# A change to a kernel

A Trainium2 kernel in Tile for eight cores. Each change is traced through the code before it is run; then its result is given, and at the end why.

## The inputs

From the reference program:

~~~python
kernel_name = 'mk_adaln_d1_jaxref_r4_da528c'
~~~

The reference program's inputs, by name, type and shape, before any split over the cores:

~~~text
L0_attn_x: bfloat16 [32, 512, 256]
L0_attn_decay_logit: bfloat16 [256]
L0_attn_W: bfloat16 [256, 256]
L0_attn_b: bfloat16 [256]
L0_attn_conv_w: bfloat16 [256, 1, 5]
L0_attn_conv_b: bfloat16 [256]
L0_ffn_Wp1: bfloat16 [256, 128]
L0_ffn_bp1: bfloat16 [128]
L0_ffn_Wp2: bfloat16 [128, 8]
L0_ffn_bp2: bfloat16 [8]
L0_ffn_W1: bfloat16 [8, 256, 512]
L0_ffn_b1: bfloat16 [8, 512]
L0_ffn_W2: bfloat16 [8, 512, 256]
L0_ffn_b2: bfloat16 [8, 256]
L0_ffn_Wo: bfloat16 [256, 256]
L0_ffn_bo: bfloat16 [256]
L0_c: bfloat16 [32, 256]
L0_wmod: bfloat16 [256, 1536]
~~~

## The kernel

This version passes the check below. Lines that stand in the diff are not repeated here, as marked.

~~~python
from concourse import bass, mybir
from concourse.libnrt import (
    PhysicalAddress,
    get_dma_mask_from_physical,
    logical_to_physical_core_id,
)
from concourse.masks import make_identity
BF = mybir.dt.bfloat16
F32 = mybir.dt.float32
U32 = mybir.dt.uint32
ACT = mybir.ActivationFunctionType
ALU = mybir.AluOpType
ET = mybir.EngineType
ALL8 = ("core_a", "core_b", "hbm")
NB = 4
T = 512
D = 256
E = 8
F = 512
EPS = 1e-5
def input_shard_spec():
    return {
        "L0_attn_x": (ALL8, None, None),
        "L0_c": (ALL8, None),
        "L0_ffn_W2": (ALL8, None, None),
    }
class Kernel:
    def __init__(self, tc, ins, outs, pools):
        self.tc, self.nc, self.ins, self.out = tc, tc.nc, ins, outs[0]
        self.cst, self.wrk, self.sml, self.pst, self.psx, self.psf, self.pso = pools
        self.t = [dict() for _ in range(NB)]
    def loads(self):
        nc, cst, ins = self.nc, self.cst, self.ins
        x = ins["L0_attn_x"]
        self.recv = cst.tile([128, NB, 7, 4, D], BF, name="recv")
# ... lines 36 to 45 stand in the diff
        self.wo = cst.tile([128, 2, D], BF, name="wo")
        self.cw = cst.tile([128, 2, 5], BF, name="cw")
        self.w1 = cst.tile([128, 2, E, F], BF, name="w1")
# ... lines 49 to 167 stand in the diff
                nc.tensor.transpose(pw[:, k, e], self.w[:, e, k * 128:(k + 1) * 128], self.ident[:])
        nc.scalar.activation(self.wT[:], pw[:].rearrange("p k e c -> p k (e c)"), ACT.Copy)
# ... lines 170 to 247 stand in the diff
        nc.gpsimd.memset(h[:, :, 0:2], 0.0)
        nc.gpsimd.memset(h[:, :, T + 2:T + 4], 0.0)
        pts = []
        for k in range(2):
            pt = self.pst.tile([128, 4, 128], BF, name="pt")
            for j in range(4):
                nc.tensor.transpose(pt[:, j], t["z1"][:, j, k * 128:(k + 1) * 128], self.ident[:])
            pts.append(pt)
        for k in range(2):
            nc.scalar.activation(h[:, k, 2:T + 2], pts[k][:].rearrange("p a b -> p (a b)"), ACT.Identity,
                                 bias=self.hbi[:, k, b:b + 1], scale=self.hsc[:, k, b:b + 1])
# ... lines 259 to 274 stand in the diff
                                     self.dg[:, k * 5 + tap],
                                     start=(q == 0 and k == 0 and tap == 0), stop=False,
                                     skip_group_check=True)
    def wmm(self, b, half):
# ... lines 279 to 284 stand in the diff
    def x1(self, b, half):
        nc, t = self.nc, self.t[b]
        if half == 0:
# ... lines 288 to 320 stand in the diff
        pts = []
        for k in range(2):
            pt = self.pst.tile([128, 4, 128], BF, name="pt")
            for j in range(4):
                nc.tensor.transpose(pt[:, j], t["z2"][:, j, k * 128:(k + 1) * 128], self.ident[:])
# ... lines 326 to 332 stand in the diff
        for k in range(2):
            nc.tensor.matmul(pl[:], self.wp1[:, k], t["h2"][:, k, T - 1:T], start=(k == 0), stop=(k == 1))
        t["gl"] = gl = self.sml.tile([128, 1], BF, name="gl")
# ... lines 336 to 358 stand in the diff
    def w2s(self, b):
        nc, t = self.nc, self.t[b]
# ... lines 361 to 404 stand in the diff
            rpa = PhysicalAddress.from_phys(root, node_id=arm.node_id_4)
            me = int(arm) % 128
            for i, (sem, lo, hi) in enumerate(parts):
                if rank == 0:
                    if i == 0:
                        cc.wait_entry_barrier(synchronizes=[recv[:]])
                    total = 0
# ... lines 412 to 425 stand in the diff
        tc.sbuf_pool(name="wrk", bufs=2) as wrk,
        tc.sbuf_pool(name="sml", bufs=4) as sml,
        tc.psum_pool(name="pst", bufs=2) as pst,
        tc.psum_pool(name="psx", bufs=2) as psx,
        tc.psum_pool(name="psf", bufs=2) as psf,
# ... lines 431 to 524 stand in the diff
~~~

## The check

Each version is built for the chip and then run in the instruction-level simulator with its race detector on. The run must end, and the outputs must be finite and agree with the reference within bounds. A version can fail by a data race, a semaphore race, a deadlock, NaN or inf, wrong values, a read of memory that it has not written, or a refusal by the build. The simulator fills memory that was never written with NaN and refuses most reads of bytes that still belong to an earlier tile. Tile gives a tile its slot at its first write; tiles of one tag take their slots in the order in which the code first writes them, while other ready work may be reordered; a deadlock over slots is found when the kernel is built.

## Change 1, to the kernel above

~~~diff
--- before.py
+++ after.py
@@ -36,10 +36,10 @@
         self.w2o_all = cst.tile([128, E, 4, D], BF, name="w2o_all")
         self.w2o_mine = cst.tile([128, 4, D], BF, name="w2o_mine")
         self.x = [cst.tile([128, 4, D], BF, name=f"x{b}") for b in range(NB)]
-        self.xp = [cst.tile([128, 4, D], BF, name=f"xp{b}") for b in range(NB)]
-        self.sma = cst.tile([5, D], BF, name="sma")
-        self.smb = cst.tile([11, D], BF, name="smb")
+        self.sma = cst.tile([7, D], BF, name="sma")
         self.b1r = cst.tile([E, F], BF, name="b1r")
+        self.b2r = cst.tile([E, D], BF, name="b2r")
+        self.bor = cst.tile([E, D], BF, name="bor")
         self.wmod = cst.tile([128, 2, 6 * D], BF, name="wmod")
         self.w = cst.tile([128, 2, D], BF, name="w")
         self.w2 = cst.tile([128, 4, D], BF, name="w2")
@@ -49,119 +49,139 @@
         self.wp1 = cst.tile([128, 2, 128], BF, name="wp1")
         self.wp2 = cst.tile([128, E], BF, name="wp2")
         self.bp1 = cst.tile([128, 1], BF, name="bp1")
-        self.bp2 = cst.tile([128, E], BF, name="bp2")
+        self.bp2 = cst.tile([1, E], BF, name="bp2")
+        self.ident = cst.tile([128, 128], BF, name="ident")
+        self.mhalf = cst.tile([128, 4], F32, name="mhalf")
         def row(ap, n=1):
             return ap.rearrange("(o f) -> o f", o=1).broadcast_to([n, ap.shape[0]])
         def xload(b, lo, hi):
             nc.sync.dma_start(out=self.x[b][:, lo:hi],
                               in_=x[b, lo * 128:hi * 128].rearrange("(j p) c -> p j c", p=128))
-        make_identity_tile = cst.tile([128, 128], BF, name="ident")
-        self.ident = make_identity_tile
+        nc.vector.memset(self.mhalf[:], -0.5)
+        warm = cst.tile([128, 1], F32, name="warm")
+        nc.scalar.activation(warm[:], self.mhalf[:, 0:1], ACT.Gelu)
+        nc.sync.dma_start(out=self.sma[0:NB], in_=ins["L0_c"][:, :])
         xload(0, 0, 2)
-        nc.scalar.dma_start(out=self.sma[0:NB], in_=ins["L0_c"][:, :])
-        nc.scalar.dma_start(out=self.sma[NB:NB + 1], in_=row(ins["L0_attn_decay_logit"]))
+        nc.sync.dma_start(out=self.sma[NB:NB + 1], in_=row(ins["L0_attn_decay_logit"]))
+        xload(0, 2, 4)
         nc.scalar.dma_start(out=self.cw[:], in_=ins["L0_attn_conv_w"].rearrange("(k p) o t -> p k (o t)", p=128))
-        xload(0, 2, 4)
+        make_identity(nc, self.ident[:])
+        nc.gpsimd.dma_start(out=self.sma[5:6], in_=row(ins["L0_attn_b"]))
+        nc.gpsimd.dma_start(out=self.sma[6:7], in_=row(ins["L0_attn_conv_b"]))
         wm = ins["L0_wmod"].rearrange("(k p) n -> p k n", p=128)
         nc.sync.dma_start(out=self.wmod[:, :, 0:3 * D], in_=wm[:, :, 0:3 * D])
+        nc.sync.dma_start(out=self.w[:], in_=ins["L0_attn_W"].rearrange("(k p) n -> p k n", p=128))
         nc.sync.dma_start(out=self.wmod[:, :, 3 * D:], in_=wm[:, :, 3 * D:])
-        nc.sync.dma_start(out=self.w[:], in_=ins["L0_attn_W"].rearrange("(k p) n -> p k n", p=128))
+        xload(1, 0, 4)
         nc.sync.dma_start(out=self.w2[:], in_=ins["L0_ffn_W2"][0].rearrange("(k p) n -> p k n", p=128))
         nc.sync.dma_start(out=self.wo[:], in_=ins["L0_ffn_Wo"].rearrange("(k p) n -> p k n", p=128))
-        xload(1, 0, 4)
-        make_identity(nc, self.ident[:])
-        nc.gpsimd.dma_start(out=self.smb[0:1], in_=row(ins["L0_attn_b"]))
-        nc.gpsimd.dma_start(out=self.smb[1:2], in_=row(ins["L0_attn_conv_b"]))
-        nc.gpsimd.dma_start(out=self.smb[2:3], in_=row(ins["L0_ffn_bo"]))
-        nc.gpsimd.dma_start(out=self.smb[3:11], in_=ins["L0_ffn_b2"][:, :])
         nc.sync.dma_start(out=self.wp1[:], in_=ins["L0_ffn_Wp1"].rearrange("(k p) n -> p k n", p=128))
         nc.sync.dma_start(out=self.wp2[:], in_=ins["L0_ffn_Wp2"][:, :])
         nc.sync.dma_start(out=self.b1r[:], in_=ins["L0_ffn_b1"][:, :])
+        nc.sync.dma_start(out=self.b2r[:], in_=ins["L0_ffn_b2"][:, :])
+        nc.sync.dma_start(out=self.bor[:], in_=row(ins["L0_ffn_bo"], E))
         nc.sync.dma_start(out=self.bp1[:], in_=ins["L0_ffn_bp1"].rearrange("(p o) -> p o", o=1))
-        nc.sync.dma_start(out=self.bp2[:], in_=row(ins["L0_ffn_bp2"], 128))
+        nc.sync.dma_start(out=self.bp2[:], in_=row(ins["L0_ffn_bp2"]))
+        xload(2, 0, 4)
         W1 = ins["L0_ffn_W1"]
         for k in range(2):
             nc.sync.dma_start(out=self.w1[:, k], in_=W1[:, k * 128:(k + 1) * 128, :].rearrange("e p f -> p e f"))
-        xload(2, 0, 4)
         xload(3, 0, 4)
-    def consts(self):
-        nc, cst = self.nc, self.cst
-        self.mhalf = cst.tile([128, 4], F32, name="mhalf")
-        nc.vector.memset(self.mhalf[:], -0.5)
-        warm = cst.tile([128, 1], F32, name="warm")
-        nc.scalar.activation(warm[:], self.mhalf[:, 0:1], ACT.Gelu)
-    def mod_setup(self):
+    def mod_in(self):
         nc, cst = self.nc, self.cst
         pt = self.pst.tile([128, 2, 8], BF, name="pt")
         for k in range(2):
-            nc.tensor.transpose(pt[:, k, 0:5], self.sma[:, k * 128:(k + 1) * 128], self.ident[0:5, 0:5])
-        ct = cst.tile([128, 2, 5], F32, name="ct")
-        th = cst.tile([128, 2, 5], F32, name="th")
+            nc.tensor.transpose(pt[:, k, 0:5], self.sma[0:5, k * 128:(k + 1) * 128], self.ident[0:5, 0:5])
+        self.ct = ct = cst.tile([128, 2, 5], F32, name="ct")
+        self.th = th = cst.tile([128, 2, 5], F32, name="th")
         nc.scalar.activation(th[:], pt[:, :, 0:5], ACT.Tanh, scale=0.5)
-        nc.vector.tensor_copy(ct[:], pt[:, :, 0:5])
-        sg = cst.tile([128, 2, 5], F32, name="sg")
-        nc.vector.tensor_scalar(sg[:], th[:], 0.5, 0.5, ALU.mult, ALU.add)
+        self.a = sg = cst.tile([128, 2, 5], F32, name="sg")
         self.scT = cst.tile([128, 2, NB], BF, name="scT")
-        nc.vector.tensor_tensor(self.scT[:], sg[:, :, 0:NB], ct[:, :, 0:NB], ALU.mult)
-        self.a = sg
         self.oma = cst.tile([128, 2], F32, name="oma")
-        nc.vector.tensor_scalar(self.oma[:], th[:, :, NB], -0.5, 0.5, ALU.mult, ALU.add)
-        psm = self.psf.tile([128, 6, 2, NB], F32, name="pf")
-        for m in (0, 1, 2, 3, 4, 5):
+        return [
+            lambda: nc.vector.tensor_copy(ct[:], pt[:, :, 0:5]),
+            lambda: nc.vector.tensor_scalar(sg[:], th[:], 0.5, 0.5, ALU.mult, ALU.add),
+            lambda: nc.vector.tensor_tensor(self.scT[:], sg[:, :, 0:NB], ct[:, :, 0:NB], ALU.mult),
+            lambda: nc.vector.tensor_scalar(self.oma[:], th[:, :, NB], -0.5, 0.5, ALU.mult, ALU.add),
+        ]
+    def mods(self, g):
+        nc, cst = self.nc, self.cst
+        psm = self.psf.tile([128, 3, 2, NB], F32, name="pf")
+        for i in range(3):
             for blk in range(2):
                 for k in range(2):
-                    nc.tensor.matmul(
-                        psm[:, m, blk], self.wmod[:, k, m * D + blk * 128:m * D + blk * 128 + 128],
-                        self.scT[:, k], start=(k == 0), stop=(k == 1))
-        md = cst.tile([128, 6, 2, NB], F32, name="md")
-        nc.vector.tensor_copy(md[:], psm[:])
-        g3 = md[:, 2:6:3]
-        ab = cst.tile([128, 2, 2, NB], F32, name="ab")
-        s2 = cst.tile([128, 2, 2, NB], F32, name="s2")
-        gg = cst.tile([128, 2, 2, NB], F32, name="gg")
-        for i, m in enumerate((2, 5)):
-            nc.vector.scalar_tensor_tensor(ab[:, i], md[:, m], -1.0, md[:, m], ALU.mult, ALU.max)
-            nc.vector.tensor_scalar(s2[:, i], md[:, m], 0.0, 2.0, ALU.is_ge, ALU.mult)
-        nc.vector.tensor_scalar(ab[:], ab[:], 0.25, None, ALU.max)
-        nc.vector.scalar_tensor_tensor(gg[:], s2[:], -1.0, ab[:], ALU.add, ALU.mult)
-        self.md, self.ga, self.gb = md, gg[:, 0], gg[:, 1]
-        self.hsc = cst.tile([128, 2, NB], F32, name="hsc")
-        self.hbi = cst.tile([128, 2, NB], F32, name="hbi")
-        self.h2sc = cst.tile([128, 2, NB], F32, name="h2sc")
+                    c0 = (3 * g + i) * D + blk * 128
+                    nc.tensor.matmul(psm[:, i, blk], self.wmod[:, k, c0:c0 + 128], self.scT[:, k],
+                                     start=(k == 0), stop=(k == 1))
+        md = cst.tile([128, 3, 2, NB], F32, name=f"md{g}")
+        ab = cst.tile([128, 2, NB], F32, name=f"ab{g}")
+        s2 = cst.tile([128, 2, NB], F32, name=f"s2{g}")
+        gg = cst.tile([128, 2, NB], F32, name=f"gg{g}")
+        sc = cst.tile([128, 2, NB], F32, name=f"sc{g}")
+        bi = cst.tile([128, 2, NB], F32, name=f"bi{g}")
+        v = nc.vector
+        if g == 0:
+            self.ga, self.hsc, self.hbi = gg, sc, bi
+            tail = [
+                lambda: v.scalar_tensor_tensor(sc[:], md[:, 1], 1.0, gg[:], ALU.add, ALU.mult),
+                lambda: v.tensor_tensor(bi[:], md[:, 0], gg[:], ALU.mult),
+            ]
+        else:
+            self.gb, self.h2sc, self.h2bi = gg, sc, md[:, 0]
+            tail = [lambda: v.tensor_scalar(sc[:], md[:, 1], 1.0, None, ALU.add)]
+        return [
+            lambda: v.tensor_copy(md[:], psm[:]),
+            lambda: v.scalar_tensor_tensor(ab[:], md[:, 2], -1.0, md[:, 2], ALU.mult, ALU.max),
+            lambda: v.tensor_scalar(s2[:], md[:, 2], 0.0, 2.0, ALU.is_ge, ALU.mult),
+            lambda: v.tensor_scalar(ab[:], ab[:], 0.25, None, ALU.max),
+            lambda: v.scalar_tensor_tensor(gg[:], s2[:], -1.0, ab[:], ALU.add, ALU.mult),
+        ] + tail
+    def iga_setup(self):
+        nc, cst = self.nc, self.cst
         self.iga = cst.tile([128, 2, NB], F32, name="iga")
-        nc.vector.scalar_tensor_tensor(self.hsc[:], md[:, 1], 1.0, self.ga, ALU.add, ALU.mult)
-        nc.vector.tensor_tensor(self.hbi[:], md[:, 0], self.ga, ALU.mult)
-    def mod_setup2(self):
-        nc, cst = self.nc, self.cst
-        md = self.md
-        nc.vector.reciprocal(self.iga[:], self.ga)
-        nc.vector.tensor_tensor(self.iga[:], self.iga[:], self.oma[:].unsqueeze(2).broadcast_to([128, 2, NB]), ALU.mult)
-        nc.vector.tensor_scalar(self.h2sc[:], md[:, 4], 1.0, None, ALU.add)
-        self.rowv = cst.tile([128, 3, 2, NB], BF, name="rowv")
-        nc.vector.tensor_copy(self.rowv[:, 0], self.ga)
-        nc.vector.tensor_scalar(self.rowv[:, 1], self.gb, 0.3, None, ALU.mult)
-        pt = self.pst.tile([128, 2, 12], BF, name="pt")
-        for k in range(2):
-            nc.tensor.transpose(pt[:, k, 0:11], self.smb[:, k * 128:(k + 1) * 128], self.ident[0:11, 0:11])
-        self.sbT = cst.tile([128, 2, 11], F32, name="sbT")
-        nc.vector.tensor_copy(self.sbT[:], pt[:, :, 0:11])
-        bs = cst.tile([128, 2], F32, name="bs")
-        nc.vector.tensor_tensor(bs[:], self.sbT[:, :, 0], self.sbT[:, :, 1], ALU.add)
-        nc.vector.tensor_tensor(self.rowv[:, 2], self.ga, bs[:].unsqueeze(2).broadcast_to([128, 2, NB]), ALU.mult)
-    def rows(self, b):
+        self.rowv = cst.tile([128, 2, 2, NB], BF, name="rowv")
+        return [
+            lambda: nc.vector.reciprocal(self.iga[:], self.ga[:]),
+            lambda: nc.vector.tensor_copy(self.rowv[:, 0], self.ga[:]),
+            lambda: nc.vector.tensor_tensor(self.iga[:], self.iga[:],
+                                            self.oma[:].unsqueeze(2).broadcast_to([128, 2, NB]), ALU.mult),
+        ]
+    def attn_bias(self):
+        nc, cst = self.nc, self.cst
+        pt = self.pst.tile([128, 2, 8], BF, name="pt")
+        for k in range(2):
+            nc.tensor.transpose(pt[:, k, 0:7], self.sma[:, k * 128:(k + 1) * 128], self.ident[0:7, 0:7])
+        bs = cst.tile([128, 2, 2], F32, name="bs")
+        bt = cst.tile([128, 2], F32, name="bt")
+        gbc = cst.tile([128, 2, NB], BF, name="gbc")
+        nc.vector.tensor_copy(bs[:], pt[:, :, 5:7])
+        nc.vector.tensor_tensor(bt[:], bs[:, :, 0], bs[:, :, 1], ALU.add)
+        nc.vector.tensor_tensor(gbc[:], self.ga[:], bt[:].unsqueeze(2).broadcast_to([128, 2, NB]), ALU.mult)
+        pr = self.pst.tile([NB, 2, 128], BF, name="pt")
+        for k in range(2):
+            nc.tensor.transpose(pr[:, k], gbc[:, k], self.ident[:])
+        self.abias = cst.tile([NB, D], BF, name="abias")
+        nc.vector.tensor_copy(self.abias[:], pr[:].rearrange("p k c -> p (k c)"))
+    def onehots(self):
+        nc, cst = self.nc, self.cst
+        self.oneh = cst.tile([E, E, 128], BF, name="oneh")
+        nc.gpsimd.tensor_copy(self.oneh[:], self.ident[0:E, 0:E].unsqueeze(2).broadcast_to([E, E, 128]))
+    def rows(self, v):
         nc = self.nc
-        self.t[b]["rbc"] = r = self.cst.tile([128, 3, D], BF, name=f"rbc{b}")
-        for lo, hi in ((0, 2), (2, 3)):
+        r = self.cst.tile([128, NB, D], BF, name=f"rbc{v}")
+        for h in range(2):
             ps = self.psf.tile([128, 2, D], F32, name="pf")
-            for v in range(lo, hi):
+            for q in range(2):
                 for k in range(2):
-                    nc.tensor.matmul(ps[:, v - lo, k * 128:(k + 1) * 128],
+                    b = 2 * h + q
+                    nc.tensor.matmul(ps[:, q, k * 128:(k + 1) * 128],
                                      self.rowv[:, v, k, b:b + 1].broadcast_to([128, 128]), self.ident[:],
                                      start=True, stop=True)
-            nc.scalar.activation(r[:, lo:hi], ps[:, 0:hi - lo], ACT.Copy)
+            nc.scalar.activation(r[:, 2 * h:2 * h + 2], ps[:], ACT.Copy)
+        return r
     def wt_setup(self):
         nc, cst = self.nc, self.cst
-        self.wT = cst.tile([128, 2, D], F32, name="wT")
+        self.wT = cst.tile([128, 2, D], BF, name="wT")
         pw = self.pst.tile([128, 2, 2, 128], BF, name="pt")
         for k in range(2):
             for e in range(2):
@@ -170,78 +190,80 @@
     def dg_setup(self):
         nc, cst = self.nc, self.cst
         self.dg = cst.tile([128, 10, 128], BF, name="dg")
-        nc.gpsimd.tensor_tensor(
-            self.dg[:], self.ident[:].unsqueeze(1).broadcast_to([128, 10, 128]),
-            self.cw[:].rearrange("p k t -> p (k t)").unsqueeze(2).broadcast_to([128, 10, 128]), ALU.mult)
+        cwf = cst.tile([128, 10], F32, name="cwf")
+        nc.gpsimd.tensor_copy(cwf[:], self.cw[:].rearrange("p k t -> p (k t)"))
+        for i in range(5):
+            nc.scalar.activation(self.dg[:, i], self.ident[:], ACT.Copy, scale=cwf[:, i:i + 1])
+        return [lambda i=i: nc.vector.tensor_scalar(self.dg[:, i], self.ident[:], cwf[:, i:i + 1], None, ALU.mult)
+                for i in range(5, 10)]
     def wga(self, b):
         nc = self.nc
-        t = self.t[b]
-        t["wga"] = wg = self.wrk.tile([128, 2, D], BF, name="wga")
-        for k in range(2):
-            nc.vector.scalar_tensor_tensor(wg[:, k], self.wT[:, k], self.iga[:, k, b:b + 1], t["rbc"][:, 0],
-                                           ALU.mult, ALU.mult)
-    def xprime(self, b):
-        self.nc.gpsimd.tensor_tensor(
-            self.xp[b][:], self.x[b][:], self.t[b]["rbc"][:, 2:3].broadcast_to([128, 4, D]), ALU.add)
-    def fold(self):
-        nc, cst = self.nc, self.cst
-        w2T = cst.tile([128, 2, F], BF, name="w2T")
+        wt = self.cst.tile([128, 2, D], F32, name=f"wgt{b}", tag="wgt")
+        self.t[b]["wga"] = wg = self.cst.tile([128, 2, D], BF, name=f"wga{b}")
+        nc.gpsimd.tensor_tensor(wt[:], self.wT[:], self.iga[:, :, b:b + 1].broadcast_to([128, 2, D]), ALU.mult)
+        nc.gpsimd.tensor_tensor(wg[:], wt[:], self.rga[:, b:b + 1, :].broadcast_to([128, 2, D]), ALU.mult)
+    def dgb_setup(self):
+        nc = self.nc
+        self.dgb = self.cst.tile([128, NB, 2, 128], BF, name="dgb")
+        nc.gpsimd.tensor_tensor(
+            self.dgb[:].rearrange("p b k c -> p (b k) c"),
+            self.ident[:].unsqueeze(1).broadcast_to([128, NB * 2, 128]),
+            self.gbT[:].rearrange("p b k -> p (b k)").unsqueeze(2).broadcast_to([128, NB * 2, 128]), ALU.mult)
+    def fold_t(self):
+        nc, cst = self.nc, self.cst
+        self.w2T = w2T = cst.tile([128, 2, F], BF, name="w2T")
         for k in range(2):
             pw = self.pst.tile([128, 4, 128], BF, name="pt")
             for m in range(4):
                 nc.tensor.transpose(pw[:, m], self.w2[:, m, k * 128:(k + 1) * 128], self.ident[:])
             nc.scalar.activation(w2T[:, k], pw[:].rearrange("p a b -> p (a b)"), ACT.Copy)
+    def fold_m(self):
+        nc = self.nc
         for h in range(2):
             pw = self.pso.tile([128, 2, D], F32, name="po")
             for q in range(2):
                 m = 2 * h + q
                 for k in range(2):
-                    nc.tensor.matmul(pw[:, q], w2T[:, k, m * 128:(m + 1) * 128], self.wo[:, k],
+                    nc.tensor.matmul(pw[:, q], self.w2T[:, k, m * 128:(m + 1) * 128], self.wo[:, k],
                                      start=(k == 0), stop=(k == 1))
             nc.scalar.activation(self.w2o_mine[:, 2 * h:2 * h + 2], pw[:], ACT.Copy)
     def bias_setup(self):
         nc, cst = self.nc, self.cst
-        self.seltab = cst.tile([128, 6, E], F32, name="seltab")
-        pb = self.pst.tile([128, 4, E], BF, name="pt")
+        pb = self.pst.tile([128, 6, E], BF, name="pt")
         for m in range(4):
             nc.tensor.transpose(pb[:, m], self.b1r[:, m * 128:(m + 1) * 128], self.ident[0:E, 0:E])
-        nc.vector.tensor_copy(self.seltab[:, 0:4], pb[:])
+        for k in range(2):
+            nc.tensor.transpose(pb[:, 4 + k], self.b2r[:, k * 128:(k + 1) * 128], self.ident[0:E, 0:E])
+        self.b1T = cst.tile([128, 4, E], F32, name="b1T")
+        nc.vector.tensor_copy(self.b1T[:], pb[:, 0:4])
         b2T = cst.tile([128, 2, E], BF, name="b2T")
-        nc.vector.tensor_copy(b2T[:], self.sbT[:, :, 3:11])
-        pd = self.pso.tile([128, 2, E], F32, name="po")
-        for o in range(2):
-            for k in range(2):
-                nc.tensor.matmul(pd[:, o], self.wo[:, k, o * 128:(o + 1) * 128], b2T[:, k],
-                                 start=(k == 0), stop=(k == 1))
-        for o in range(2):
-            nc.vector.tensor_scalar(self.seltab[:, 4 + o], pd[:, o], self.sbT[:, o, 2:3], 0.3, ALU.add, ALU.mult)
+        nc.vector.tensor_copy(b2T[:], pb[:, 4:6])
+        pd = self.pso.tile([E, D], F32, name="po")
+        for k in range(2):
+            nc.tensor.matmul(pd[:], b2T[:, k], self.wo[:, k], start=(k == 0), stop=(k == 1))
+        dl = cst.tile([E, D], BF, name="dl")
+        nc.vector.tensor_tensor(dl[:], pd[:], self.bor[:], ALU.add)
+        self.dlg = cst.tile([E, NB, D], BF, name="dlg")
+        nc.vector.tensor_tensor(self.dlg[:], self.rgb[0:E], dl[:].unsqueeze(1).broadcast_to([E, NB, D]), ALU.mult)
         self.bp1f = cst.tile([128, 1], F32, name="bp1f")
         nc.vector.tensor_copy(self.bp1f[:], self.bp1[:])
-        self.bp2f = cst.tile([128, E], F32, name="bp2f")
-        nc.vector.tensor_copy(self.bp2f[:], self.bp2[:])
-        self.iota = cst.tile([128, E], F32, name="iota")
-        for e in range(E):
-            nc.vector.memset(self.iota[:, e:e + 1], float(e))
-    def ln1_stats(self, b, js=range(4)):
-        nc, t = self.nc, self.t[b]
-        if "mv1" not in t:
-            t["st1"] = self.sml.tile([128, 4, 6], F32, name="st1")
-            t["mv1"] = self.sml.tile([128, 4, 2], F32, name="mv1")
-            t["ve1"] = self.sml.tile([128, 4], F32, name="ve1")
-            t["rs1"] = self.sml.tile([128, 4], F32, name="rs1")
-        for j in js:
-            nc.vector.bn_stats(t["st1"][:, j], self.x[b][:, j])
-            nc.vector.bn_aggr(t["mv1"][:, j], t["st1"][:, j])
-        lo, hi = js[0], js[-1] + 1
-        nc.vector.tensor_scalar(t["ve1"][:, lo:hi], t["mv1"][:, lo:hi, 1], EPS, None, ALU.add)
-        nc.gpsimd.tensor_tensor(t["rs1"][:, lo:hi], t["ve1"][:, lo:hi], self.mhalf[:, lo:hi], ALU.pow)
-    def z1(self, b, js=range(4)):
-        nc, t = self.nc, self.t[b]
-        if "z1" not in t:
-            t["z1"] = self.wrk.tile([128, 4, D], BF, name="z1")
-        for j in js:
-            nc.vector.tensor_scalar(t["z1"][:, j], self.x[b][:, j], t["mv1"][:, j, 0:1], t["rs1"][:, j:j + 1],
-                                    ALU.subtract, ALU.mult)
+    def ln1_stats(self, b):
+        nc, t = self.nc, self.t[b]
+        st = self.sml.tile([128, 4, 6], F32, name="st1")
+        t["mv1"] = mv = self.sml.tile([128, 4, 2], F32, name="mv1")
+        ve = self.sml.tile([128, 4], F32, name="ve1")
+        t["rs1"] = rs = self.sml.tile([128, 4], F32, name="rs1")
+        def last():
+            nc.vector.tensor_scalar(ve[:], mv[:, :, 1], EPS, None, ALU.add)
+            nc.gpsimd.tensor_tensor(rs[:], ve[:], self.mhalf[:], ALU.pow)
+        return ([lambda j=j: nc.vector.bn_stats(st[:, j], self.x[b][:, j]) for j in range(4)]
+                + [lambda j=j: nc.vector.bn_aggr(mv[:, j], st[:, j]) for j in range(4)] + [last])
+    def z1(self, b):
+        nc, t = self.nc, self.t[b]
+        t["z1"] = z = self.wrk.tile([128, 4, D], BF, name="z1")
+        return [lambda j=j: nc.vector.tensor_scalar(z[:, j], self.x[b][:, j], t["mv1"][:, j, 0:1],
+                                                    t["rs1"][:, j:j + 1], ALU.subtract, ALU.mult)
+                for j in range(4)]
     def tr1(self, b):
         nc, t = self.nc, self.t[b]
         t["h"] = h = self.wrk.tile([128, 2, T + 4], BF, name="h")
@@ -259,16 +281,16 @@
     def scan(self, b):
         nc, t = self.nc, self.t[b]
         t["s"] = s = self.wrk.tile([128, 2, T], BF, name="s")
-        for k in range(2):
-            nc.vector.tensor_tensor_scan(s[:, k], self.a[:, k, NB:NB + 1].broadcast_to([128, T]),
-                                         t["h"][:, k, 2:T + 2], 0.0, ALU.mult, ALU.add)
+        return [lambda k=k: nc.vector.tensor_tensor_scan(
+            s[:, k], self.a[:, k, NB:NB + 1].broadcast_to([128, T]), t["h"][:, k, 2:T + 2], 0.0, ALU.mult, ALU.add)
+            for k in range(2)]
     def conv(self, b, half):
         nc, t = self.nc, self.t[b]
         px = self.psx.tile([128, 2, D], F32, name="px")
         t[f"px{half}"] = px
-        for q in range(2):
-            j = 2 * half + q
-            for k in range(2):
+        for k in range(2):
+            for q in range(2):
+                j = 2 * half + q
                 for tap in range(5):
                     nc.tensor.matmul(px[:, q, k * 128:(k + 1) * 128],
                                      t["h"][:, k, j * 128 + tap:j * 128 + tap + 128],
@@ -279,6 +301,8 @@
         nc, t = self.nc, self.t[b]
         for q in range(2):
             j = 2 * half + q
+            nc.tensor.matmul(t[f"px{half}"][:, q], self.oneh[0:NB, b, :], self.abias[:],
+                             start=False, stop=False, skip_group_check=True)
             for k in range(2):
                 nc.tensor.matmul(t[f"px{half}"][:, q], t["s"][:, k, j * 128:(j + 1) * 128], t["wga"][:, k],
                                  start=False, stop=(k == 1), skip_group_check=True)
@@ -288,33 +312,33 @@
             t["x1"] = self.wrk.tile([128, 4, D], BF, name="x1")
             t["sm2"] = self.sml.tile([128, 4], F32, name="sm2")
             t["sq2"] = self.sml.tile([128, 4], F32, name="sq2")
-        for q in range(2):
-            j = 2 * half + q
-            nc.vector.scalar_tensor_tensor(t["x1"][:, j], t[f"px{half}"][:, q], 1.0, self.xp[b][:, j],
+        def one(j, q):
+            nc.vector.scalar_tensor_tensor(t["x1"][:, j], t[f"px{half}"][:, q], 1.0, self.x[b][:, j],
                                            ALU.mult, ALU.add, accum_out=t["sm2"][:, j:j + 1])
-    def sq(self, b, half):
-        nc, t = self.nc, self.t[b]
-        for q in range(2):
-            j = 2 * half + q
             scr = self.wrk.tile([128, D], BF, name="scr")
             nc.scalar.activation(scr[:], t["x1"][:, j], ACT.Square, accum_out=t["sq2"][:, j:j + 1])
+        return [lambda q=q: one(2 * half + q, q) for q in range(2)]
     def ln2(self, b):
         nc, t = self.nc, self.t[b]
         t["mu2"] = mu = self.sml.tile([128, 4], F32, name="mu2")
         m2 = self.sml.tile([128, 4], F32, name="m2")
         ve = self.sml.tile([128, 4], F32, name="ve2")
         t["rs2"] = rs = self.sml.tile([128, 4], F32, name="rs2")
-        nc.vector.tensor_scalar(mu[:], t["sm2"][:], 1.0 / D, None, ALU.mult)
-        nc.vector.tensor_tensor(m2[:], mu[:], mu[:], ALU.mult)
-        nc.vector.scalar_tensor_tensor(ve[:], t["sq2"][:], 1.0 / D, m2[:], ALU.mult, ALU.subtract)
-        nc.vector.tensor_scalar(ve[:], ve[:], 0.0, EPS, ALU.max, ALU.add)
-        nc.gpsimd.tensor_tensor(rs[:], ve[:], self.mhalf[:], ALU.pow)
+        def last():
+            nc.vector.tensor_scalar(ve[:], ve[:], 0.0, EPS, ALU.max, ALU.add)
+            nc.gpsimd.tensor_tensor(rs[:], ve[:], self.mhalf[:], ALU.pow)
+        return [
+            lambda: nc.vector.tensor_scalar(mu[:], t["sm2"][:], 1.0 / D, None, ALU.mult),
+            lambda: nc.vector.tensor_tensor(m2[:], mu[:], mu[:], ALU.mult),
+            lambda: nc.vector.scalar_tensor_tensor(ve[:], t["sq2"][:], 1.0 / D, m2[:], ALU.mult, ALU.subtract),
+            last,
+        ]
     def z2(self, b):
         nc, t = self.nc, self.t[b]
         t["z2"] = z = self.wrk.tile([128, 4, D], BF, name="z2")
-        for j in range(4):
-            nc.vector.tensor_scalar(z[:, j], t["x1"][:, j], t["mu2"][:, j:j + 1], t["rs2"][:, j:j + 1],
-                                    ALU.subtract, ALU.mult)
+        return [lambda j=j: nc.vector.tensor_scalar(z[:, j], t["x1"][:, j], t["mu2"][:, j:j + 1],
+                                                    t["rs2"][:, j:j + 1], ALU.subtract, ALU.mult)
+                for j in range(4)]
     def tr2(self, b):
         nc, t = self.nc, self.t[b]
         t["h2"] = h2 = self.wrk.tile([128, 2, T], BF, name="h2")
@@ -326,7 +350,7 @@
             pts.append(pt)
         for k in range(2):
             nc.scalar.activation(h2[:, k], pts[k][:].rearrange("p a b -> p (a b)"), ACT.Identity,
-                                 bias=self.md[:, 3, k, b:b + 1], scale=self.h2sc[:, k, b:b + 1])
+                                 bias=self.h2bi[:, k, b:b + 1], scale=self.h2sc[:, k, b:b + 1])
     def r1(self, b):
         nc, t = self.nc, self.t[b]
         pl = self.pso.tile([128, 1], F32, name="po")
@@ -336,23 +360,16 @@
         nc.scalar.activation(gl[:], pl[:], ACT.Gelu, bias=self.bp1f[:])
     def r2(self, b):
         nc, t = self.nc, self.t[b]
-        pg = self.pso.tile([128, E], F32, name="po")
-        nc.tensor.matmul(pg[:], t["gl"][:].broadcast_to([128, 128]), self.wp2[:], start=True, stop=True)
-        lg = self.sml.tile([128, E], F32, name="lg")
-        nc.vector.tensor_tensor(lg[:], pg[:], self.bp2f[:], ALU.add)
-        mx = self.sml.tile([128, 8], F32, name="mx")
-        t["ix"] = ix = self.sml.tile([128, 8], U32, name="ix")
-        nc.vector.max_with_indices(mx[:], ix[:], lg[:])
-        ixf = self.sml.tile([128, 1], F32, name="ixf")
-        nc.vector.tensor_copy(ixf[:], ix[:, 0:1])
-        oh = self.sml.tile([128, E], F32, name="oh")
-        nc.vector.tensor_scalar(oh[:], self.iota[:], ixf[:], None, ALU.is_equal)
-        pr = self.sml.tile([128, 6, E], F32, name="pr")
-        nc.vector.tensor_tensor(pr[:], self.seltab[:], oh[:].unsqueeze(1).broadcast_to([128, 6, E]), ALU.mult)
-        t["sel"] = sel = self.sml.tile([128, 6], F32, name="sel")
-        nc.vector.tensor_reduce(sel[:], pr[:], mybir.AxisListType.X, ALU.add)
-        t["rbi"] = rbi = self.sml.tile([128, 2], F32, name="rbi")
-        nc.vector.tensor_tensor(rbi[:], sel[:, 4:6], self.gb[:, :, b], ALU.mult)
+        pg = self.pso.tile([1, E], F32, name="po")
+        nc.tensor.matmul(pg[:], t["gl"][:], self.wp2[:], start=True, stop=True)
+        lg = self.sml.tile([1, E], F32, name="lg")
+        mx = self.sml.tile([1, 8], F32, name="mx")
+        t["ix"] = ix = self.sml.tile([1, 8], U32, name="ix")
+        return [
+            lambda: nc.vector.tensor_tensor(lg[:], pg[:], self.bp2[:], ALU.add),
+            lambda: nc.vector.max(mx[:], lg[:]),
+            lambda: nc.vector.max_index(ix[:], mx[:], lg[:]),
+        ]
     def load_sel(self, b, engine):
         return self.nc.values_load(self.t[b]["ix"][0:1, 0:1], engines=[engine], min_val=0, max_val=E - 1,
                                    skip_runtime_bounds_check_because="argmax over 8 experts")
@@ -361,44 +378,43 @@
         sel = self.load_sel(b, ET.Pool)
         t["w2s"] = w = self.wrk.tile([128, 4, D], BF, name="w2s")
         nc.gpsimd.tensor_tensor(w[:].unsqueeze(1), self.w2o_all[:, bass.ds(sel, 1)],
-                                t["rbc"][:, 1:2].unsqueeze(1).broadcast_to([128, 1, 4, D]), ALU.mult)
-    def res(self, b, k):
-        nc, t = self.nc, self.t[b]
-        if k == 0:
-            t["rT"] = self.wrk.tile([128, 2, T], BF, name="rT")
-        nc.scalar.activation(t["rT"][:, k], t["h2"][:, k], ACT.Identity,
-                             bias=t["rbi"][:, k:k + 1], scale=self.gb[:, k, b:b + 1])
-    def ffn1(self, b):
-        nc, t = self.nc, self.t[b]
-        sel = self.load_sel(b, ET.PE)
-        t["h3"] = h3 = self.wrk.tile([128, 4, T], BF, name="h3")
-        for m in range(4):
+                                self.rgb[:, b:b + 1].unsqueeze(1).broadcast_to([128, 1, 4, D]), ALU.mult)
+    def ffn1(self, b, ms=range(4)):
+        nc, t = self.nc, self.t[b]
+        if "sel" not in t:
+            t["sel"] = self.load_sel(b, ET.PE)
+            t["sela"] = self.load_sel(b, ET.Activation)
+            t["h3"] = self.wrk.tile([128, 4, T], BF, name="h3")
+        sel, sela, h3 = t["sel"], t["sela"], t["h3"]
+        for m in ms:
             pf = self.psf.tile([128, T], F32, name="pf")
             for k in range(2):
                 nc.tensor.matmul(pf[:], self.w1[:, k, bass.ds(sel, 1), m * 128:(m + 1) * 128],
                                  t["h2"][:, k], start=(k == 0), stop=(k == 1))
-            if m == 0:
-                self.res(b, 0)
-            nc.scalar.activation(h3[:, m], pf[:], ACT.Gelu, bias=t["sel"][:, m:m + 1])
-        self.res(b, 1)
-    def ffn2(self, b, half):
+            nc.scalar.activation(h3[:, m], pf[:], ACT.Gelu, bias=self.b1T[:, m, bass.ds(sela, 1)])
+    def ffn2(self, b, half, fine=False):
         nc, t = self.nc, self.t[b]
         if half == 0:
             t["x2"] = self.wrk.tile([128, 4, D], BF, name="x2")
         po = self.pso.tile([128, 2, D], F32, name="po")
         for q in range(2):
             j = 2 * half + q
+            for k in range(2):
+                nc.tensor.matmul(po[:, q, k * 128:(k + 1) * 128], t["h2"][:, k, j * 128:(j + 1) * 128],
+                                 self.dgb[:, b, k], start=(q == 0 and k == 0), stop=False, skip_group_check=True)
+            nc.tensor.matmul(po[:, q], self.oneh[:, bass.ds(t["sel"], 1), :], self.dlg[:, b],
+                             start=False, stop=False, skip_group_check=True)
             for m in range(4):
                 nc.tensor.matmul(po[:, q], t["h3"][:, m, j * 128:(j + 1) * 128], t["w2s"][:, m],
-                                 start=(q == 0 and m == 0), stop=False, skip_group_check=True)
-            for k in range(2):
-                nc.tensor.matmul(po[:, q, k * 128:(k + 1) * 128], t["rT"][:, k, j * 128:(j + 1) * 128],
-                                 self.ident[:], start=False, stop=(k == 1), skip_group_check=True)
-        nc.vector.tensor_tensor(t["x2"][:, 2 * half:2 * half + 2], po[:], t["x1"][:, 2 * half:2 * half + 2], ALU.add)
+                                 start=False, stop=(m == 3), skip_group_check=True)
+        def add(lo, hi):
+            nc.vector.tensor_tensor(t["x2"][:, 2 * half + lo:2 * half + hi], po[:, lo:hi],
+                                    t["x1"][:, 2 * half + lo:2 * half + hi], ALU.add)
+        return [lambda: add(0, 1), lambda: add(1, 2)] if fine else [lambda: add(0, 2)]
     def send(self, b, parts):
         tc, nc, cc, out, recv = self.tc, self.nc, self.cc, self.out, self.recv
         x2 = self.t[b]["x2"]
-        ov = out.rearrange("n (j p) c -> n p j c", p=128)
+        ov = out.rearrange("(r n) (j p) c -> n p r j c", n=NB, p=128)
         for arm in tc.SwitchCoreId([ET.Pool, ET.SP], n=512):
             rank = arm.logical % 8
             root = logical_to_physical_core_id(arm.logical - rank, arm.node_id_4, trn_type="TRN2")
@@ -412,14 +428,20 @@
                     for r in range(1, 8):
                         ph = logical_to_physical_core_id(arm.logical + r, arm.node_id_4, trn_type="TRN2")
                         total += bin(get_dma_mask_from_physical(ph, root)).count("1")
-                    nc.sync.dma_start(out=ov[b, :, lo:hi], in_=x2[:, lo:hi])
+                    nc.sync.dma_start(out=ov[b, :, 0, lo:hi], in_=x2[:, lo:hi])
                     cc.wait_inc(sem, total, acquire=[recv[:, b, :, lo:hi]])
-                    for r in range(1, 8):
-                        nc.sync.dma_start(out=ov[r * NB + b, :, lo:hi], in_=recv[:, b, r - 1, lo:hi])
+                    for j in range(lo, hi):
+                        nc.sync.dma_start(out=ov[b, :, 1:8, j], in_=recv[:, b, :, j])
                 else:
                     cc.remote_dma(recv[:, b, rank - 1, lo:hi], x2[:, lo:hi], remote_sem=sem,
                                   pid=rpa.pnc, routing_id=rpa.rid,
                                   dma_engine_mask=get_dma_mask_from_physical(me, root))
+def run(*seqs):
+    seqs = [list(s) for s in seqs]
+    while any(seqs):
+        for s in seqs:
+            if s:
+                s.pop(0)()
 def kernel(tc, ins, outs):
     with (
         tc.sbuf_pool(name="cst", bufs=1) as cst,
@@ -431,94 +453,119 @@
         tc.psum_pool(name="pso", bufs=2) as pso,
     ):
         K = Kernel(tc, ins, outs, (cst, wrk, sml, pst, psx, psf, pso))
+        K.recv = None
         with tc.manual_schedule():
             K.loads()
-            K.consts()
-            K.dg_setup()
-            K.ln1_stats(0, range(0, 2))
-            K.ln1_stats(0, range(2, 4))
-            K.mod_setup()
-            K.z1(0)
-            K.tr1(0)
-            K.mod_setup2()
-            K.fold()
-            K.wt_setup()
-            K.rows(0)
-            K.wga(0)
-            K.scan(0)
-            K.xprime(0)
-        with tc.collective(
-            replica_groups=[list(range(8))], shared_outs=[K.w2o_all[:], K.recv[:]], sems=2 + NB
-        ) as cc:
-            K.cc = cc
-            sems = cc.sems
-            with tc.manual_schedule():
-                inc = cc.remote_dma_broadcast_einops(
-                    K.w2o_all[:].rearrange("p r m o -> p r (m o)"),
-                    K.w2o_mine[:].rearrange("p m o -> p (m o)"),
-                    remote_sem=sems[0], repeat="R p f -> S p R f")
-                K.conv(0, 0)
-                K.conv(0, 1)
-                K.ln1_stats(1)
-                K.z1(1)
-                K.wmm(0, 0)
-                K.x1(0, 0)
-                K.sq(0, 0)
-                K.wmm(0, 1)
-                K.x1(0, 1)
-                K.sq(0, 1)
-                K.tr1(1)
-                K.rows(1)
-                K.bias_setup()
-                K.xprime(1)
-                K.ln2(0)
-                K.wga(1)
-                K.scan(1)
-                K.z2(0)
-                K.conv(1, 0)
-                K.conv(1, 1)
-                K.ln1_stats(2)
-                K.z1(2)
-                K.tr1(2)
-                K.rows(2)
-                K.xprime(2)
-                cc.wait_inc(sems[0], inc, acquire=[K.w2o_all[:]])
-                for i in range(NB):
-                    K.tr2(i)
-                    if i + 1 < NB:
-                        K.wmm(i + 1, 0)
-                        K.wmm(i + 1, 1)
-                    K.r1(i)
-                    if i + 1 < NB:
-                        K.x1(i + 1, 0)
-                        K.sq(i + 1, 0)
-                        K.x1(i + 1, 1)
-                        K.sq(i + 1, 1)
-                    if i + 2 < NB:
-                        K.conv(i + 2, 0)
-                    K.r2(i)
-                    if i + 2 < NB:
-                        K.conv(i + 2, 1)
-                    if i + 3 < NB:
-                        K.ln1_stats(i + 3)
-                        K.z1(i + 3)
+            body(K, tc)
+    return None
+def body(K, tc):
+    nc = K.nc
+    with tc.collective(
+        replica_groups=[list(range(8))], shared_outs=[K.w2o_all[:], K.recv[:]], sems=3 + NB
+    ) as cc:
+        K.cc = cc
+        sems = cc.sems
+        min_ = K.mod_in()
+        st0 = K.ln1_stats(0)
+        dg = K.dg_setup()
+        run(st0[0:2])
+        run(min_, st0[2:4])
+        run(st0[4:])
+        run(dg)
+        m0 = K.mods(0)
+        run(m0, K.z1(0))
+        K.wt_setup()
+        K.tr1(0)
+        K.conv(0, 0)
+        m1 = K.mods(1)
+        run(K.iga_setup(), m1)
+        K.gbT = cst_gb(K)
+        K.rga = K.rows(0)
+        K.onehots()
+        K.wga(0)
+        K.attn_bias()
+        run(K.scan(0), [])
+        K.conv(0, 1)
+        st1 = K.ln1_stats(1)
+        run(st1)
+        K.fold_t()
+        K.fold_m()
+        run(K.z1(1))
+        inc = cc.remote_dma_broadcast_einops(
+            K.w2o_all[:].rearrange("p r m o -> p r (m o)"),
+            K.w2o_mine[:].rearrange("p m o -> p (m o)"),
+            remote_sem=sems[0], repeat="R p f -> S p R f")
+        K.wmm(0, 0)
+        K.wmm(0, 1)
+        K.tr1(1)
+        run(K.x1(0, 0))
+        run(K.x1(0, 1))
+        K.rgb = K.rows(1)
+        K.wga(1)
+        K.conv(1, 0)
+        K.conv(1, 1)
+        st2 = K.ln1_stats(2)
+        run(st2, K.ln2(0))
+        K.bias_setup()
+        run(K.z2(0))
+        run(K.scan(1))
+        run(K.z1(2))
+        K.tr1(2)
+        K.dgb_setup()
+        K.wga(2)
+        cc.wait_inc(sems[0], inc, acquire=[K.w2o_all[:]])
+        for i in range(NB):
+            if i < NB - 1:
+                K.tr2(i)
+                K.wmm(i + 1, 0)
+                K.wmm(i + 1, 1)
+                K.r1(i)
+                run(K.x1(i + 1, 0))
+                run(K.x1(i + 1, 1))
+                if i + 2 < NB:
+                    K.conv(i + 2, 0)
+                ro = K.r2(i)
+                l2 = K.ln2(i + 1)
+                if i + 3 < NB:
+                    run(K.ln1_stats(i + 3), ro, [lambda: K.w2s(i)])
+                else:
+                    run(ro, l2[:3])
                     K.w2s(i)
-                    if i + 1 < NB:
-                        K.ln2(i + 1)
-                    K.ffn1(i)
-                    if i + 2 < NB:
-                        K.wga(i + 2)
-                        K.scan(i + 2)
-                    if i + 1 < NB:
-                        K.z2(i + 1)
-                    if i + 3 < NB:
-                        K.tr1(i + 3)
-                        K.rows(i + 3)
-                        K.xprime(i + 3)
-                    K.ffn2(i, 0)
-                    K.ffn2(i, 1)
-                    if i + 1 < NB:
-                        K.send(i, [(sems[1 + i], 0, 4)])
-                    else:
-                        K.send(i, [(sems[1 + i], 0, 2), (sems[2 + i], 2, 4)])
-    return None
+                    l2 = l2[3:]
+                if i + 2 < NB:
+                    K.conv(i + 2, 1)
+                    run(K.scan(i + 2), l2)
+                else:
+                    run(l2)
+                if i + 3 < NB:
+                    run(K.z1(i + 3))
+                if i + 3 < NB:
+                    K.wga(i + 3)
+                K.ffn1(i)
+                run(K.z2(i + 1))
+                if i + 3 < NB:
+                    K.tr1(i + 3)
+            if i == NB - 2:
+                K.tr2(i + 1)
+                run(K.ffn2(i, 0))
+                K.r1(i + 1)
+                run(K.ffn2(i, 1))
+                ro = K.r2(i + 1)
+                run(ro)
+                K.w2s(i + 1)
+                K.send(i, [(sems[1 + i], 0, 4)])
+            elif i == NB - 1:
+                K.ffn1(i)
+                run(K.ffn2(i, 0))
+                run(K.ffn2(i, 1, fine=True))
+                K.send(i, [(sems[1 + i], 0, 2), (sems[2 + i], 2, 3), (sems[3 + i], 3, 4)])
+            else:
+                run(K.ffn2(i, 0))
+                run(K.ffn2(i, 1))
+                K.send(i, [(sems[1 + i], 0, 4)])
+def cst_gb(K):
+    nc = K.nc
+    nc.vector.tensor_scalar(K.rowv[:, 1], K.gb[:], 0.3, None, ALU.mult)
+    g = K.cst.tile([128, NB, 2], F32, name="gbT")
+    nc.vector.tensor_copy(g[:], K.gb[:].rearrange("p k b -> p b k"))
+    return g
~~~

### Trace

1. Hunks in order.
- Tiles and loads: `xp` and `smb` go; `sma` becomes `[7, D]`; `b2r`, `bor` and a one-partition `bp2` appear; DMA order changes.
- Setup: `mod_setup` becomes `mod_in` and `mods(g)`, returning lists of lambdas. New are `iga_setup`, `attn_bias`, `onehots`, and `rows(v)` per vector.
- `wT` to BF, `dg` on ACT and DVE, `wga` on Pool with tag `wgt`, `dgb`, `fold` split, `dlg` in place of `seltab`.
- `ln1_stats`, `z1`, `scan`, `x1`, `ln2`, `z2`, `r2` and `ffn2` return lists.
- - `conv` exchanges the k and q loops; `wmm` gains a bias matmul; `ffn2` takes its residual matmuls from `h2` and `dgb` in place of `rT` and `ident`, and gains a bias matmul.
- `send`: one DMA per j covers seven ranks; `sems=3 + NB`.
- `run(*seqs)` and `body` replace the old schedule.

2. Small transposes. `sma` rows 0 to 3 hold c, 4 the decay, and 5 and 6 the biases. `mod_in` reads `self.sma[0:5, ...]`; `attn_bias` reads all seven. Each row has a DMA in `loads`. An odd-count bf16 transpose zeroes the next half-word by the Trainium skill's PSUM page. With 5 or 7 elements in a stride of 8 that is index 5 or 7, and neither read (`0:5`, `5:7`) includes it.

3. `mods`. For g=1, `c0 = (3 * g + i) * D + blk * 128` gives vectors 3, 4, 5; `h2bi` is `md[:, 0]`, vector 3, and `h2sc` is vector 4 plus 1, as before. The 12 groups in one bank each run k=0 then k=1 to completion before the next start, so a cleared bit hits no open sum. `psm` is 3*2*4*4 = 96 bytes.

4. `conv`. Is the one start still the first matmul in the bank? Order is k=0,q=0,tap=0 first, and `start=(q == 0 and k == 0 and tap == 0)` names it. The other three column blocks find clear bits, overwrite on tap 0 and add afterwards. `wmm` then adds `oneh[0:NB, b, :]` by `abias`: `oneh[p, e, :]` is 1 only at p = e, so each token gets row b, ga*(b + conv_b). Both are written in `onehots` and `attn_bias`, ahead of `K.wmm(0, 0)`.

5. `ffn2`. The start is at q=0,k=0, the first issued. `dgb[:, b, k]` is diag(gb), `h2` supplies the residual, and `dlg` is 0.3*gb*(b2@Wo + bo), using `rgb` from `rows(1)`. `rowv[:, 1]` is written in `cst_gb` before `rows(1)`, and `bias_setup` comes after `K.rgb = K.rows(1)`. The algebra equals the removed `rT` with `rbi`.

6. Slots. `px` has two: conv(0,0) and conv(0,1) are drained by the two `x1` runs before conv(1,0); in trip 0 x1(1,·) precedes conv(2,0); in trip 1 x1(2,·) precedes conv(3,0). `h`: h(2) reuses h(0), whose scan(0) and convs precede `tr1(2)`; h(3) reuses h(1), read last by scan(1) and conv(1,1). `h2(3)` is written in trip 2 while h2(2) lives; its slot was h2(1)'s, and ffn2(1) ended in trip 1. `x1(2)` in trip 1 follows ffn2(0). The single `wgt` slot is written and read on Pool in pairs, in order. No cycle appears.

7. Semaphores. Batches 0 to 2 use `sems[1]` to `sems[3]`; batch 3 uses 4, 5 and 6; the broadcast uses 0. That is seven, equal to `3 + NB`. `recv[:, b, :, j]` and `ov[b, :, 1:8, j]` are both [128, 7, 256], read after `wait_inc` on the range holding j.

8. `run` by hand. It walks the sequences round-robin: `for s in seqs: if s: s.pop(0)()`. A short list therefore ends early; it does not wait for a longer neighbour. `run(min_, st0[2:4])` and `run(m0, K.z1(0))` interleave independent lists: z1 needs `rs1`, issued by `run(st0[4:])`. In `run(K.iga_setup(), m1)` the iga list needs `ga` and `oma`, both earlier. `run(st2, K.ln2(0))` needs sums from x1(0,·), already run.

9. Trip i=0: `run(K.ln1_stats(i + 3), ro, [lambda: K.w2s(i)])`. Does `w2s` follow the argmax? `ro` has three entries: the add into `lg`, `vector.max` into `mx`, and `nc.vector.max_index(ix[:], mx[:], lg[:])`.
- Round 1: `bn_stats(st[0])`; the `lg` add; then `K.w2s(0)`, the only entry of its list.
- Round 2: `bn_stats(st[1])`; `max`.
- Round 3: `bn_stats(st[2])`; `max_index`, the first write of `ix`.
So `w2s(0)` is issued two rounds before `ix` is written.

10. What does that early call read? `sel = self.load_sel(b, ET.Pool)` calls `values_load(self.t[b]["ix"][0:1, 0:1], ...)`. `t["ix"]` was created in `r2(0)` as `ix = self.sml.tile([1, 8], U32, name="ix")`, and nothing else writes it. Could dependency tracking put the load after `max_index`? Tracking works on the order in which instructions are traced: the load comes first, so `max_index` is a later write that must follow the read, not a producer. `manual_schedule` gives no licence to reverse that pair either. Batch 0 is the first user of `ix`, so no earlier index stands there: the bytes are unwritten, and the tile has not even had the first write that gives it a slot.

11. Other trips. i=1 and i=2: the first has 1+3 = 4, not below NB, so `run(ro, l2[:3])` finishes `ro` before `K.w2s(i)`. Batch 3 uses `run(ro)` and then `K.w2s(i + 1)`. In trip 0 the loads in `ffn1(0)` come after the run and are in order. Only the `w2s` of batch 0 is misplaced.

12. Weighing. Steps 2 to 8 leave no earlier fault. The load of `ix` in trip 0 is early on every schedule, as it is set by the order of the calls. An undefined index could also reach `bass.ds(sel, 1)` and select a wrong expert, but the read itself is met first. Whether the refusal appears while building or in the simulator, it concerns a read of never-written data. The forecast is a failure by reading `ix` before its first write; a hang over the unassigned slot is the less likely form.

Verdict before the run: it reads memory that it has not written, or goes out of bounds (chance of passing: 4 in 100).

### Result

The version read memory that it had not written, or went out of bounds.

~~~text
concourse.bass_interp.WorkerFailure: Worker process crashed during simulation: 2 (exit code 1), 3 (exit code 1), 6 (exit code 1), 8 (exit code 1)
Worker 2 raised RuntimeError: Attempt to read data for sbuf tensor ix_672 (id: 115) accessed memory that's uninitialized
(The other workers' errors are in this exception's `raised`, and on stderr.)
~~~

## Trying a fix

Steps 9 and 10 found this fault: `ix_672` is batch 0's `ix` tile, and the uninitialized read that worker 2 reports is the index load in `w2s(0)`. The repair must trace that call after `max_index`; appending it to `ro` does so and keeps the interleaving.

~~~diff
--- before.py
+++ after.py
@@ -528,5 +528,5 @@
                 l2 = K.ln2(i + 1)
                 if i + 3 < NB:
-                    run(K.ln1_stats(i + 3), ro, [lambda: K.w2s(i)])
+                    run(K.ln1_stats(i + 3), ro + [lambda: K.w2s(i)])
                 else:
                     run(ro, l2[:3])
~~~

The joined list issues the add, `max`, `max_index` and then `w2s(0)` in round 4, so the load has its producer; nine statistics entries still interleave. No tile or semaphore is added. On Pool, `w2s(0)` still precedes the `pow` of batch 3, and neither needs the other. The remaining risk is a wrong value or a race in the trips that the early read hid. A pass is likely. Chance of passing: 88 in 100.

The patched version passed the check.

The run confirms that the index load is sound once it is traced after `max_index`; the patched version was not run on a chip. The patch cures the fault and gives up nothing of the change: `w2s(0)` moves from round 1 to round 4, between the nine statistics entries. The trips with i=1 and i=2, and batch 3, already finish `ro` first, so no other printed place needs mending.

## Why change 1 failed

Dependencies follow the order in which instructions are traced: a later write of a tile is no producer for an earlier read. That comes from the language's tracking, and the refusal of unwritten bytes from the check. Before the change `K.r2(i)` ran whole ahead of `K.w2s(i)`, so the load always had its producer.

Results on a chip could be wrong too: the Pool register would take whatever the bytes held, and `self.w2o_all[:, bass.ds(sel, 1)]` could pick a wrong expert or run outside the tile. This was not run.

The trace in hindsight. The forecast before the first run was right. Step 9 decided it by running the round-robin by hand, and step 10 closed the escape that tracking might put the load after `max_index`. Step 11's count holds: 1+3 = 4 fails the condition, so only trip 0 is affected.

One count is false: step 3 speaks of 12 groups in the bank, but `mods` issues six groups there, three vectors by two blocks, of two matmuls each. Its conclusion stands, since each group still ends before the next one starts.

The result settles step 12's doubt about form: the refusal came in simulation, as an uninitialized read, and not as a hang over the unassigned slot. Step 10's remark that `manual_schedule` permits no reversal rests on builder behaviour that is not printed. The pass of the patched version bears out the cause, and it shows that no further fault the check can see was hidden behind the early read.

To carry over. When direct calls become lists of closures that a round-robin helper interleaves, write out the rounds and check that a consumer placed in another list is not called before the entry that writes what it reads.
